# A change to a kernel

A Trainium2 kernel in Tile. Each change is traced through the code before it is run; then its result is given, and at the end why.

## The inputs

From the reference program:

~~~python
kernel_name = 'mk_macaron_d2_jaxref_r8_055f7f'
~~~

The reference program's inputs, by name, type and shape:

~~~text
L0_attn_x: float32 [4, 512, 128]
L0_attn_w_qkv: float32 [128, 384]
L0_attn_w_proj: float32 [128, 128]
L0_attn_b_proj: float32 [128]
L0_ffn_g1: float32 [128]
L0_ffn_Wq: float32 [128, 128]
L0_ffn_Wdkv: float32 [128, 64]
L0_ffn_Wuk: float32 [64, 128]
L0_ffn_Wuv: float32 [64, 128]
L0_ffn_Wo: float32 [128, 128]
L0_ffn_g2: float32 [128]
L0_ffn_gate_w: float32 [128, 8]
L0_ffn_w1: float32 [8, 128, 256]
L0_ffn_w2: float32 [8, 256, 128]
L1_attn_ln1_g: float32 [4, 128]
L1_attn_ln1_b: float32 [4, 128]
L1_attn_Wq: float32 [4, 128, 256]
L1_attn_bq: float32 [4, 256]
L1_attn_Wk: float32 [4, 128, 256]
L1_attn_bk: float32 [4, 256]
L1_attn_w_g: float32 [4, 256, 1]
L1_attn_Wp: float32 [4, 256, 256]
L1_attn_bp: float32 [4, 256]
L1_attn_Wf: float32 [4, 256, 128]
L1_attn_bf: float32 [4, 128]
L1_attn_ln2_g: float32 [4, 128]
L1_attn_ln2_b: float32 [4, 128]
L1_attn_W1: float32 [4, 128, 512]
L1_attn_b1: float32 [4, 512]
L1_attn_W2: float32 [4, 512, 128]
L1_attn_b2: float32 [4, 128]
L1_ffn_Wr: float32 [8, 128]
L1_ffn_Wqkv: float32 [8, 128, 384]
L1_ffn_Wo: float32 [8, 128, 128]
~~~

## The kernel

This version passes the check below. Parts that the changes do not touch are left out, as marked.

~~~python
from contextlib import ExitStack, contextmanager
import concourse.bass as bass
import concourse.tile as tile
from concourse import mybir
from concourse._compat import with_exitstack
from concourse.masks import make_causal_mask, make_identity
F32 = mybir.dt.float32
BF16 = mybir.dt.bfloat16
AF = mybir.ActivationFunctionType
ALU = mybir.AluOpType
AX = mybir.AxisListType
P = 128
B = 4
NC = 4
T = NC * P
NG = 4
NH = 16
HD = P // NH
GAP, LAG = 8, 2
NE = 8
FH = 2
KSEL = T // 8
NPAIR = NE // 2
DEPTH = 4
NROT = 64
HROT = NROT // 2
AT_T, AT_G, YG = P + NROT, P + NROT + 1, P + NROT + 1 + NE
NEG = -1.0e30
ROW_BF, ROW_B2, ROW_N = 0, 128, 256
COL_G1, COL_B1, COL_G2, COL_B2, COL_BP, COL_BH, COL_BQK, COL_N = 0, 1, 2, 3, 4, 6, 10, 14
@with_exitstack
# ... lines 32 to 38 stand in the diff
        with ExitStack() as st:
            for name, n in split.items():
                psum[name] = st.enter_context(tc.tile_pool(name=f"ps_{name}", bufs=n, space=bass.MemoryType.PSUM))
            ring["of"] = list(split)[:1]
            yield
    def bank():
        name = ring["of"][ring["at"] % len(ring["of"])]
        ring["at"] += 1
        return psum[name].tile([P, T], F32, tag=name, name="bank")
    X = const.tile([P, B, NC, P], F32, name="X")
# ... lines 49 to 75 stand in the diff
    places = const.tile([P, T], F32, name="places")
# ... lines 77 to 84 stand in the diff
            out=before,
            in_=ones[:, 0 : NE * NE].rearrange("p (e f) -> p e f", f=NE),
            pattern=[[1, NE], [-1, NE]],
            compare_op=ALU.is_gt,
# ... lines 89 to 92 left out
        nc.gpsimd.iota(
            slots, pattern=[[1, KSEL]], base=1, channel_multiplier=0, allow_small_or_imprecise_dtypes=True
# ... lines 95 to 99 left out
        for r in range(NPAIR):
            for i in range(2):
                nc.gpsimd.memset(mine[i * KSEL : (i + 1) * KSEL, r, 2 * r + i : 2 * r + i + 1], 1.0)
    def in_turn(runs):
        t = 0
        while runs:
            for start, run in list(runs):
                if start <= t and next(run, 0) == 0:
                    runs.remove((start, run))
            t += 1
    last_root = [None]
    def rsqrt(src, n):
# ... lines 112 to 114 left out
    def moments(src):
        st = small.tile([P, NC, 6], F32, name="st")
# ... lines 117 to 122 left out
    def ln_stats(src, eps):
        mv = moments(src)
        v = small.tile([P, NC], F32, name="v")
        nc.gpsimd.tensor_scalar(v, mv[:, :, 1], eps, None, ALU.add)
        return mv, rsqrt(v, NC)
    def ln_apply(dst, src, stats):
        mv, r = stats
        for c in range(NC):
            nc.vector.tensor_scalar(
                dst[:, c, :], src[:, c, :], mv[:, c, 0:1], r[:, c : c + 1], ALU.subtract, ALU.mult
            )
    def layernorm(dst, src, eps):
        ln_apply(dst, src, ln_stats(src, eps))
    def rms_stats(src, eps):
        mv = moments(src)
        v = small.tile([P, NC], F32, name="v")
        nc.vector.tensor_tensor(v, mv[:, :, 0], mv[:, :, 0], ALU.mult)
        nc.vector.scalar_tensor_tensor(v, v, eps, mv[:, :, 1], ALU.add, ALU.add)
        return rsqrt(v, NC)
    def rms_apply(dst, src, r):
        for c in range(NC):
            nc.vector.tensor_scalar(dst[:, c, :], src[:, c, :], r[:, c : c + 1], None, ALU.mult)
    def transposed(src):
        ps = bank()
        for c in range(NC):
            nc.tensor.transpose(ps[:, c * P : (c + 1) * P], src[:, c, :], ident)
        return ps
    def by_chunk(ps):
# ... lines 151 to 179 stand in the diff
            for i in range(2):
                nc.vector.memset(qAs[i], 0.0)
                nc.vector.memset(kAs[i], 0.0)
                nc.sync.dma_start(kAs[i][HD : P : 32, :, :], ones[0:4, :].unsqueeze(1).to_broadcast([4, NG, T]))
            PER = NG * NC
            mixed = set()
            class Task:
                def __init__(self, part, b, k):
                    self.part, self.b, self.k = part, b, k
                    self.causal = part != "full"
                    i = k % 2
                    self.qA, self.kA, self.vA = qAs[i], kAs[i], vAs[i]
                    self.ready = False
                def prepare(self):
                    b = self.b
                    while self.part == "full" and (0, b) not in mixed:
                        yield
                    h = wp.tile([P, NC, P], F32, name="h", bufs=1)
                    hT = wp.tile([P, T], F32, name="hT", bufs=1)
                    s = ln_stats(X[:, b], 1e-5)
                    yield
                    if self.part == "full":
                        ln_apply(h, X[:, b], s)
                        nc.gpsimd.tensor_tensor(
                            X[:, b], X[:, b], late["a_bo"].unsqueeze(1).to_broadcast([P, NC, P]), op=ALU.add
# ... lines 205 to 209 left out
                    else:
# ... lines 211 to 219 left out
                        src = wp.tile([64, T], F32, name="cT", bufs=1)
# ... lines 221 to 242 left out
                def values(self):
# ... lines 244 to 253 left out
                    heads = pv.rearrange("p (u s d) -> p u s d", s=2, d=HD)
# ... lines 255 to 267 left out
                def divided(self, half, oU):
# ... lines 269 to 274 left out
                    nc.vector.tensor_tensor(
                        self.o.rearrange("p c (j u s d) -> p (c j) u s d", u=2, s=2, d=HD)[:, :, half],
                        both[:, :, :, 0, :],
                        r.unsqueeze(3).to_broadcast([P, NC * 4, 2, HD]),
                        ALU.mult,
                    )
                def finish(self, half, oU):
# ... lines 282 to 286 left out
                    oT = wp.tile([P, T], F32, name="oT", bufs=1)
                    nc.scalar.copy(oT, transposed(self.o))
                    yield
                    po = bank()
                    w = late["a_wo"] if self.part == "full" else f_wo
# ... lines 292 to 295 left out
                    dst = (X if self.part == "full" else Y)[:, self.b]
                    nc.vector.tensor_tensor(dst, by_chunk(po), dst, ALU.add)
                    if self.part != "full":
                        background.append(gates(self))
            now = [0]
            background, beside, waiting, mixing = [], [], [], []
            def step_background():
                while background and next(background[0], 0) == 0:
                    background.pop(0)
# ... lines 305 to 312 stand in the diff
            def attention(tasks, loads):
                units = [(t, g, i) for t in tasks for g in range(NG) for i in range(NC)]
                nm, es, acc, later = {}, {}, {}, []
                def rows(t, i):
                    return (i + 1) * P if t.causal else T
                def first(t, i):
                    kc = NC - 1 - i if t.causal else i
                    return (kc * P if t.causal else 0), kc
                def maxima(n, j):
                    t, g, i = units[n]
                    ps = psum["score"].tile([P, T], F32, tag="score", name="score")
# ... lines 324 to 333 left out
                def reduce_max(n, j, ps):
                    t, g, i = units[n]
                    w = rows(t, i)
                    if (t, g) not in nm:
                        nm[t, g] = small.tile([P, NC * 4], F32, name="nm")
# ... lines 339 to 356 left out
                    ps = psum[ring].tile([P, T], F32, tag=ring, name="key")
# ... lines 358 to 366 left out
                def exponent(n, j, ps):
                    q0, _ = first(units[n][0], units[n][2])
# ... lines 369 to 371 left out
                def mask(n, j):
                    q0, _ = first(units[n][0], units[n][2])
# ... lines 374 to 383 left out
                def products(n, part):
                    t, g, i = units[n]
                    q0, kc = first(t, i)
                    mid = q0 + max(256, (T - q0) // 2)
                    lo, hi = (q0, min(mid, T)) if part == 0 else (min(mid, T), T)
                    half = g // 2
                    if g % 2 == 0 and i == 0 and part == 0:
                        acc[t, half] = psum["acc"].tile([P, T], F32, tag="acc", name="acc")
                    if lo < hi:
                        for j in range(4):
                            nc.tensor.matmul(
                                acc[t, half][32 * j : 32 * j + 32, lo:hi],
                                lhsT=t.vA[:, kc, 4 * j + g, :],
                                rhs=es[n][:, j, lo:hi],
                                start=(g % 2 == 0 and i == 0 and part == 0),
                                stop=(g % 2 == 1 and i == NC - 1),
                                skip_group_check=True,
                            )
                    if part == 1:
                        es.pop(n)
                        if g % 2 == 1 and i == NC - 1:
                            oU = wp.tile([P, T], F32, name="oU")
                            nc.scalar.copy(oU, acc.pop((t, half)))
                            background.append(t.finish(half, oU))
                for n in range(len(units) + GAP + LAG):
# ... lines 409 to 412 left out
                    x = n - GAP if 0 <= n - GAP < len(units) else None
                    y = n - GAP - LAG if 0 <= n - GAP - LAG < len(units) else None
                    if n % PER == 1 and n // PER + 1 < len(tasks):
                        t = tasks[n // PER + 1]
# ... lines 417 to 426 stand in the diff
                            reduce_max(s, j, ps)
                        for j, ps in zip(xj, xp):
                            exponent(x, j, ps)
# ... lines 430 to 455 stand in the diff
                for c in range(NC):
                    nc.tensor.matmul(
                        pl[:, c * NE : (c + 1) * NE],
                        lhsT=tT[:, c * P : (c + 1) * P],
                        rhs=f_gate,
# ... lines 461 to 472 stand in the diff
                nc.gpsimd.tensor_tensor(
                    same.rearrange("p c e f -> p c (e f)"),
                    same.rearrange("p c e f -> p c (e f)"),
                    before.rearrange("p e f -> p (e f)").unsqueeze(1).to_broadcast([P, NC, NE * NE]),
# ... lines 477 to 515 stand in the diff
                        for f in range(FH):
                            nc.tensor.matmul(
                                py[:, i * P : (i + 1) * P],
                                lhsT=hids[e][:, f, c * P : (c + 1) * P],
                                rhs=late["f_w2"][:, e, f, :],
                                start=(f == 0),
                                stop=(f == FH - 1),
                            )
                    for i in range(2):
                        c = 2 * k + i
# ... lines 526 to 531 stand in the diff
                yield from hidden(0, 0)
                yield from hidden(0, 1)
                for e in range(NE):
                    for k in range(2):
                        if e + 1 < NE:
                            yield from hidden(e + 1, k)
                        yield from combine(e, k)
                nc.gpsimd.tensor_tensor(acc, acc, Y[:, b], op=ALU.add)
                nc.vector.scalar_tensor_tensor(X[:, b], acc, 0.5, X[:, b], ALU.mult, ALU.add)
                mixed.add((task.k // (2 * B), b))
            parts = ["latent", "full", "latent"]
            tasks = [Task(part, b, B * i + b) for i, part in enumerate(parts) for b in range(B)]
            for _ in tasks[0].prepare():
                pass
            with tc.issue_after(last_root[0]):
                for vA in vAs:
                    nc.gpsimd.memset(vA, 0.0)
# ... lines 549 to 620 stand in the diff
                        r = 2 * k + i
                        for c in range(NC):
# ... lines 623 to 643 stand in the diff
                        e = 2 * r + i
                        nc.tensor.matmul(
                            ps[i * KSEL : (i + 1) * KSEL, 0 : 3 * P],
                            lhsT=xg[:, e * KSEL : (e + 1) * KSEL],
                            rhs=late["m_wqkv"][:, e, :],
# ... lines 649 to 651 left out
                    both = ps[:, 0 : 2 * P].rearrange("p (k n) -> p k n", k=2)
                    halves = both[:, :, 0:NROT].rearrange("p k (h n) -> p k h n", h=2)
                    cos = xs[:, r, P : P + HROT].unsqueeze(1).unsqueeze(1).to_broadcast([P, 2, 2, HROT])
# ... lines 655 to 670 stand in the diff
                for r in range(NPAIR):
                    cols = slice(r * P, (r + 1) * P)
                    nc.tensor.matmul(pscore[:, cols], lhsT=qT[:, cols], rhs=kT[:, cols], start=True, stop=False)
                    nc.tensor.matmul(pscore[:, cols], lhsT=ident_h, rhs=paired, start=False, stop=True)
                nm = small.tile([P, NPAIR], F32, name="nmp")
# ... lines 676 to 682 stand in the diff
                        pscore[:, r * P : (r + 1) * P],
                        AF.Exp,
                        bias=nm[:, r : r + 1],
                        scale=P**-0.5,
                        accum_out=total[:, r : r + 1],
# ... lines 688 to 700 stand in the diff
                for r in range(NPAIR):
# ... lines 702 to 708 stand in the diff
                for e in range(NE):
                    r0 = (e % 2) * KSEL
                    nc.tensor.matmul(
                        pw[r0 : r0 + KSEL, (e // 2) * P : (e // 2 + 1) * P],
                        lhsT=av[:, e * KSEL : (e + 1) * KSEL],
                        rhs=late["m_wo"][:, e, :],
# ... lines 715 to 721 stand in the diff
                for c in range(NC):
                    for r in range(NPAIR):
                        nc.tensor.matmul(
                            po[:, c * P : (c + 1) * P],
                            lhsT=back[:, r, c * P : (c + 1) * P],
                            rhs=xp[:, r, :],
                            start=(r == 0),
                            stop=(r == NPAIR - 1),
                        )
# ... lines 731 to 740 stand in the diff
                in_=ident,
                pattern=[[0, P]],
                compare_op=ALU.is_ge,
                fill=-1.0,
                base=P - 2,
                channel_multiplier=-1,
            )
# ... lines 748 to 755 stand in the diff
                bqk = wp.tile([P, 2 * A], F32, name="bqk")
                nc.sync.dma_start(bqk, a["l_bqk"][i])
                wpT = wp.tile([P, 2, A], F32, name="wpT")
# ... lines 759 to 765 left out
                for _ in range(3):
                    yield
                L = wp.tile([P, P], F32, name="L")
                nc.vector.tensor_scalar(
                    L[:, 0 : P - 1], fold[:, 0 : P - 1], cols[:, COL_G1 : COL_G1 + 1], None, ALU.mult
# ... lines 771 to 773 left out
                ps = bank()
# ... lines 775 to 792 left out
                wa = wp.tile([P, A + P + 1], F32, name="wa")
                nc.vector.tensor_tensor(wa[:, 0:A], ps[:, 0:A], bqk[:, 0:A], ALU.add)
                wk = wp.tile([P, A], F32, name="wk")
                nc.vector.tensor_tensor(wk, ps[:, A : 2 * A], bqk[:, A : 2 * A], ALU.add)
                yield
                ps = bank()
# ... lines 799 to 803 left out
                nc.scalar.copy(wT, by_chunk(ps))
                nc.vector.tensor_tensor(
                    wT[:, :, P - 1], wT[:, :, P - 1], cols[:, COL_BQK : COL_BQK + 4], ALU.add
                )
                yield
                ps = bank()
# ... lines 810 to 813 left out
                nc.vector.tensor_copy(wa[:, A : A + P + 1], ps[:, 0 : P + 1])
                yield
                ps = bank()
                for f in range(2):
                    nc.tensor.matmul(ps[:, 0:P], lhsT=ones[:, 0:P], rhs=bpw[:, f, :], start=(f == 0), stop=(f == 1))
# ... lines 819 to 829 stand in the diff
                    mv = moments(y)
                    v = small.tile([P, NC], F32, name="v")
                    nc.gpsimd.tensor_scalar(v, mv[:, :, 1], 1e-6, None, ALU.add)
                    r = rsqrt(v, NC)
                    yield
                    for c in range(NC):
                        nc.vector.tensor_scalar(
# ... lines 837 to 841 left out
                            ALU.mult,
                        )
                    nc.gpsimd.tensor_tensor(y, y, crow.unsqueeze(1).to_broadcast([P, NC, P]), op=ALU.add)
                    yield
                    hT = wp.tile([P, T], F32, name=f"hT{b}", bufs=1)
                    nc.scalar.copy(hT, transposed(h))
                    yield
                    ss = small.tile([P, NC, 2], F32, name="ss")
                    pq = wp.tile([P, NC, P + 1], F32, name="pq")
                    for c in range(NC):
                        lhsT = hT[:, c * P : (c + 1) * P]
                        pa, pb = bank(), bank()
                        nc.tensor.matmul(pa[:, 0 : A + P + 1], lhsT=lhsT, rhs=wa, start=True, stop=True)
                        nc.tensor.matmul(pb[:, 0:A], lhsT=lhsT, rhs=wk, start=True, stop=True)
# ... lines 856 to 935 left out
                    nc.scalar.activation(
# ... lines 937 to 939 left out
                        scale=cols[:, COL_G2 : COL_G2 + 1],
# ... lines 941 to 943 left out
                    hid = wp.tile([P, 4, T], F32, name="hid")
                    for f in range(4):
                        ps = bank()
                        nc.tensor.matmul(ps, lhsT=w1[:, f * P : (f + 1) * P], rhs=h2T, start=True, stop=True)
                        nc.scalar.activation(hid[:, f, :], ps, AF.Gelu, bias=cols[:, COL_BH + f : COL_BH + f + 1])
                        yield
                    pm = bank()
                    for c in range(NC):
                        for f in range(4):
                            nc.tensor.matmul(
                                pm[:, c * P : (c + 1) * P],
                                lhsT=hid[:, f, c * P : (c + 1) * P],
                                rhs=w2[:, f, :],
                                start=(f == 0),
                                stop=(f == 3),
                            )
                        if c % 2 == 1:
# ... lines 961 to 979 stand in the diff
        return np.asarray(inputs[name])
    d = {"x": get("L0_attn_x")}
    d["f_cols"] = np.stack([get("L0_ffn_g1"), get("L0_ffn_g2")], axis=1)
    d["f_wq"] = get("L0_ffn_Wq")
    d["f_wdkv"] = get("L0_ffn_Wdkv")
    d["f_wuk"] = get("L0_ffn_Wuk")
    d["f_wuv"] = get("L0_ffn_Wuv")
    d["f_wo"] = get("L0_ffn_Wo")
    d["f_gate"] = get("L0_ffn_gate_w")
    d["f_w1"] = get("L0_ffn_w1")
    d["f_w2"] = get("L0_ffn_w2")
    w = get("L0_attn_w_qkv")
    d["a_wq"] = w[:, 0:P]
    d["a_wk"] = w[:, P : 2 * P]
    d["a_wv"] = w[:, 2 * P : 3 * P]
    d["a_wo"] = get("L0_attn_w_proj")
    d["a_bo"] = get("L0_attn_b_proj")
    d["m_wr"] = get("L1_ffn_Wr").T
    d["m_wqkv"] = get("L1_ffn_Wqkv")
    half = NROT // 2
    d["m_wo"] = get("L1_ffn_Wo")
# ... lines 1001 to 1003 left out
    d["m_trig"] = np.concatenate([cos, sin, np.arange(T, dtype=f32)[:, None]], axis=1)
# ... lines 1005 to 1033 left out
~~~

## The check

Each version is built for the chip and then run in the instruction-level simulator with its race detector on. The run must end, and the outputs must be finite and agree with the reference within bounds. A version can fail by a data race, a semaphore race, a deadlock, NaN or inf, wrong values, a read of memory that it has not written, or a refusal by the build. The simulator fills memory that was never written with NaN and refuses most reads of bytes that still belong to an earlier tile. Tile gives a tile its slot at its first write; tiles of one tag take their slots in the order in which the code first writes them, while other ready work may be reordered; a deadlock over slots is found when the kernel is built.

## Change 1, to the kernel above

~~~diff
--- before.py
+++ after.py
@@ -32,7 +32,7 @@
 def tile_macaron(ctx: ExitStack, tc: tile.TileContext, a: dict, out: bass.AP):
     nc = tc.nc
     const = ctx.enter_context(tc.tile_pool(name="const", bufs=1))
-    small = ctx.enter_context(tc.tile_pool(name="small", bufs=4))
+    small = ctx.enter_context(tc.tile_pool(name="small", bufs=10))
     psum, ring = {}, {"of": [], "at": 0}
     @contextmanager
     def banks(**split):
@@ -49,27 +49,17 @@
     Y = const.tile([P, B, NC, P], F32, name="Y")
     for b in range(B):
         nc.sync.dma_start(X[:, b], a["x"][b].rearrange("(c p) d -> p c d", p=P))
-    def load(name, shape, src, eng=nc.scalar):
-        t = const.tile(shape, F32, name=f"sb_{name}")
-        eng.dma_start(t, src)
+    def load(name, shape, src, pool):
+        t = pool.tile(shape, F32, name=f"sb_{name}", bufs=1)
+        nc.scalar.dma_start(t, src)
         return t
-    f_cols = load("f_cols", [P, 2], a["f_cols"])
-    f_wdkv = load("f_wdkv", [P, 64], a["f_wdkv"])
-    f_wq = load("f_wq", [P, P], a["f_wq"])
-    f_wuk = load("f_wuk", [64, P], a["f_wuk"])
-    f_wuv = load("f_wuv", [64, P], a["f_wuv"])
-    f_wo = load("f_wo", [P, P], a["f_wo"])
-    f_gate = load("f_gate", [P, NE], a["f_gate"])
     ident = const.tile([P, P], F32, name="ident")
     make_identity(nc, ident)
     mhalf = const.tile([P, 8], F32, name="mhalf")
     nc.gpsimd.memset(mhalf, -0.5)
     ones = const.tile([P, T], F32, name="ones")
     nc.gpsimd.memset(ones, 1.0)
-    zeros = const.tile([4, T], F32, name="zeros")
-    nc.vector.memset(zeros, 0.0)
     ident_h = const.tile([P, P], BF16, name="ident_h")
-    causal = const.tile([P, T], F32, name="causal")
     paired = const.tile([P, P], BF16, name="paired")
     before = const.tile([P, NE, NE], F32, name="before")
     slots = const.tile([P, KSEL], F32, name="slots")
@@ -77,8 +67,6 @@
     mine = const.tile([P, NPAIR, NE], F32, name="mine")
     def constants():
         nc.gpsimd.tensor_copy(ident_h, ident)
-        nc.gpsimd.memset(causal, 0.0)
-        make_causal_mask(nc, causal[:, T - P : T], mask_val=NEG)
         make_causal_mask(nc, paired, mask_val=NEG)
         nc.gpsimd.memset(paired[KSEL:P, 0:KSEL], NEG)
         nc.gpsimd.affine_select(
@@ -151,29 +139,41 @@
         return ps.rearrange("p (c d) -> p c d", d=P)
     late = {}
     def load_late(names):
-        for name, shape, src in names:
-            t = const.tile(shape, F32, name=f"sb_{name}")
+        for name, shape, src, pool in names:
+            t = pool.tile(shape, F32, name=f"sb_{name}", bufs=1)
             tc.keep_in_program_order(nc.sync.dma_start(t, src))
             late[name] = t
-    mixture_loads = [
-        ("f_w1", [P, NE, FH * P], a["f_w1"].rearrange("e d f -> d e f")),
-        ("f_w2", [P, NE, FH, P], a["f_w2"].rearrange("e (h p) d -> p e h d", p=P)),
-    ]
-    full_loads = [(n, [P, P], a[n]) for n in ("a_wq", "a_wk", "a_wv", "a_wo")]
-    full_loads.append(("a_bo", [P, P], a["a_bo"].partition_broadcast(P)))
     second_loads = [
-        ("m_wr", [P, NE], a["m_wr"]),
-        ("m_wqkv", [P, NE, 3 * P], a["m_wqkv"].rearrange("e i j -> i e j")),
-        ("m_wo", [P, NE, P], a["m_wo"].rearrange("e j i -> j e i")),
-        ("l_cols", [P, DEPTH, COL_N], a["l_cols"]),
-        ("l_rows", [P, DEPTH, ROW_N], a["l_rows"].partition_broadcast(P)),
+        ("m_wr", [P, NE], a["m_wr"], const),
+        ("m_wqkv", [P, NE, 3 * P], a["m_wqkv"].rearrange("e i j -> i e j"), const),
+        ("m_wo", [P, NE, P], a["m_wo"].rearrange("e j i -> j e i"), const),
+        ("l_cols", [P, DEPTH, COL_N], a["l_cols"], const),
+        ("l_rows", [P, DEPTH, ROW_N], a["l_rows"].partition_broadcast(P), const),
     ]
     def first_layer():
         with (
             banks(mix=2, score=3, key=2, acc=1),
-            tc.tile_pool(name="wp", bufs=2) as wp,
-            tc.tile_pool(name="heads", bufs=1) as hp,
+            tc.tile_pool(name="mixture", bufs=2, side="right") as xp,
+            ExitStack() as until_mixed,
         ):
+            wp = until_mixed.enter_context(tc.tile_pool(name="wp", bufs=2, side="right"))
+            hp = until_mixed.enter_context(tc.tile_pool(name="heads", bufs=1, side="right"))
+            f_wq = load("f_wq", [P, P], a["f_wq"], wp)
+            f_wdkv = load("f_wdkv", [P, 64], a["f_wdkv"], wp)
+            f_wuk = load("f_wuk", [64, P], a["f_wuk"], wp)
+            f_wuv = load("f_wuv", [64, P], a["f_wuv"], wp)
+            f_wo = load("f_wo", [P, P], a["f_wo"], wp)
+            f_cols = load("f_cols", [P, 2], a["f_cols"], xp)
+            f_gate = load("f_gate", [P, NE], a["f_gate"], xp)
+            mixture_loads = [
+                ("f_w1", [P, NE, FH * P], a["f_w1"].rearrange("e d f -> d e f"), xp),
+                ("f_w2", [P, NE, FH, P], a["f_w2"].rearrange("e (h p) d -> p e h d", p=P), xp),
+            ]
+            full_loads = [(n, [P, P], a[n], wp) for n in ("a_wq", "a_wk", "a_wv", "a_wo")]
+            full_loads.append(("a_bo", [P, P], a["a_bo"].partition_broadcast(P), wp))
+            zeros = hp.tile([4, T], F32, name="zeros")
+            nc.vector.memset(zeros, 0.0)
+            causal = hp.tile([P, T], F32, name="causal")
             qAs = [hp.tile([P, NG, T], F32, name=f"qA{i}") for i in range(2)]
             kAs = [hp.tile([P, NG, T], F32, name=f"kA{i}") for i in range(2)]
             vAs = [hp.tile([P, NC, NH, 32], F32, name=f"vA{i}") for i in range(2)]
@@ -305,8 +305,8 @@
                 for run in list(beside):
                     if next(run, 0) == 0:
                         beside.remove(run)
-            def step_mixture():
-                if not mixing and waiting:
+            def step_mixture(early):
+                if not early and not mixing and waiting:
                     mixing.append(waiting.pop(0))
                 if mixing and next(mixing[0], 0) == 0:
                     mixing.pop()
@@ -417,10 +417,10 @@
                         background.append(t.prepare())
                         beside.append(t.place())
                     todo, later[:] = later[:], []
-                    mixed_in = bool(mixing or waiting)
                     for part in range(2):
+                        step_mixture(True)
                         sj, xj = (0, 1) if part == 0 else (2, 3), (2, 3) if part == 0 else (0, 1)
-                        ring = "mix" if part == 1 and not mixed_in else "key"
+                        ring = "mix" if part == 1 and not mixing else "key"
                         sp = [maxima(s, j) for j in sj] if s is not None else []
                         xp = [shifted(x, j, ring) for j in xj] if x is not None else []
                         for j, ps in zip(sj, sp):
@@ -430,26 +430,22 @@
                         if x is not None and units[x][0].causal:
                             mask(x, xj[0])
                         if y is not None:
-                            for k in range(2) if mixed_in and part == 0 else () if mixed_in else (part,):
-                                products(y, k)
+                            products(y, part)
                         if part == 0:
                             for f in todo:
                                 f()
-                        if part == 1 or not mixed_in or n % 2 == 0:
-                            step_background()
-                        if part == 1:
-                            for _ in range(2):
-                                step_mixture()
+                        step_background()
+                        step_mixture(False)
                     if s is not None and units[s][2] == NC - 1:
                         later.append(lambda t=units[s][0], g=units[s][1]: place_maxima(t, g))
             def gates(task):
                 b = task.b
                 s = rms_stats(Y[:, b], 1e-6)
                 yield
-                h = wp.tile([P, NC, P], F32, name="h", bufs=1)
+                h = xp.tile([P, NC, P], F32, name="h", bufs=1)
                 rms_apply(h, Y[:, b], s)
                 yield
-                tT = wp.tile([P, T], F32, name="tT")
+                tT = xp.tile([P, T], F32, name="tT")
                 nc.scalar.activation(tT, transposed(h), AF.Copy, scale=f_cols[:, 1:2])
                 yield
                 pl = bank()
@@ -461,12 +457,12 @@
                         start=True,
                         stop=True,
                     )
-                lg = wp.tile([P, NC, NE], F32, name="lg")
+                lg = xp.tile([P, NC, NE], F32, name="lg")
                 nc.vector.tensor_copy(lg, pl[:, 0 : NC * NE].rearrange("p (c e) -> p c e", e=NE))
                 mine = lg.unsqueeze(3).to_broadcast([P, NC, NE, NE])
                 theirs = lg.unsqueeze(2).to_broadcast([P, NC, NE, NE])
-                more = wp.tile([P, NC, NE, NE], F32, name="more", bufs=1)
-                same = wp.tile([P, NC, NE, NE], F32, name="same", bufs=1)
+                more = xp.tile([P, NC, NE, NE], F32, name="more", bufs=1)
+                same = xp.tile([P, NC, NE, NE], F32, name="same", bufs=1)
                 nc.vector.tensor_tensor(more, theirs, mine, ALU.is_gt)
                 nc.vector.tensor_tensor(same, theirs, mine, ALU.is_equal)
                 yield
@@ -477,39 +473,40 @@
                     op=ALU.mult,
                 )
                 nc.gpsimd.tensor_tensor(more, more, same, op=ALU.add)
-                top = wp.tile([P, NC], F32, name="top")
+                top = xp.tile([P, NC], F32, name="top")
                 nc.vector.tensor_reduce(top, lg, axis=AX.X, op=ALU.max)
                 nc.vector.tensor_tensor(lg, lg, top.unsqueeze(2).to_broadcast([P, NC, NE]), ALU.subtract)
                 yield
-                rank = wp.tile([P, NC, NE], F32, name="rank")
+                rank = xp.tile([P, NC, NE], F32, name="rank")
                 nc.vector.tensor_reduce(rank, more, axis=AX.X, op=ALU.add)
-                ex = wp.tile([P, NC, NE], F32, name="ex")
+                ex = xp.tile([P, NC, NE], F32, name="ex")
                 nc.scalar.activation(ex, lg, AF.Exp)
                 waiting.append(experts(task, tT, rank, ex))
             def experts(task, tT, rank, ex):
                 b = task.b
-                comb = wp.tile([P, NC, NE], F32, name="comb")
+                comb = xp.tile([P, NC, NE], F32, name="comb")
                 nc.vector.scalar_tensor_tensor(comb, rank, 1.5, ex, ALU.is_lt, ALU.mult)
-                s = wp.tile([P, NC], F32, name="s")
+                s = xp.tile([P, NC], F32, name="s")
                 nc.vector.tensor_reduce(s, comb, axis=AX.X, op=ALU.add)
                 nc.vector.tensor_scalar(s, s, 2.0, None, ALU.mult)
-                rs = wp.tile([P, NC], F32, name="rs")
+                rs = xp.tile([P, NC], F32, name="rs")
                 nc.vector.reciprocal(rs, s)
                 nc.vector.tensor_tensor(comb, comb, rs.unsqueeze(2).to_broadcast([P, NC, NE]), ALU.mult)
-                acc = wp.tile([P, NC, P], F32, name="sum")
+                acc = xp.tile([P, NC, P], F32, name="sum")
                 hids, yes = {}, {}
                 def hidden(e, f):
                     if f == 0:
-                        hids[e] = wp.tile([P, FH, T], F32, name="hid")
+                        hids[e] = xp.tile([P, FH, T], F32, name="hid")
                     ph = bank()
                     nc.tensor.matmul(ph, lhsT=late["f_w1"][:, e, f * P : (f + 1) * P], rhs=tT, start=True, stop=True)
-                    th = wp.tile([P, T], F32, name="th")
+                    th = xp.tile([P, T], F32, name="th")
                     nc.scalar.activation(th, ph, AF.Tanh, scale=0.5)
+                    yield
                     nc.vector.scalar_tensor_tensor(hids[e][:, f, :], th, 1.0, ph, ALU.add, ALU.mult)
                     yield
                 def combine(e, k):
                     if k == 0:
-                        yes[e] = acc if e == 0 else wp.tile([P, NC, P], F32, name="ye")
+                        yes[e] = acc if e == 0 else xp.tile([P, NC, P], F32, name="ye")
                     py = bank()
                     for i in range(2):
                         c = 2 * k + i
@@ -526,6 +523,7 @@
                         nc.scalar.activation(
                             yes[e][:, c, :], py[:, i * P : (i + 1) * P], AF.Copy, scale=comb[:, c, e : e + 1]
                         )
+                    yield
                     if k == 1 and e > 0:
                         nc.gpsimd.tensor_tensor(acc, acc, yes[e], op=ALU.add)
                     yield
@@ -549,72 +547,110 @@
                     split = vA.rearrange("p c (u s) k -> p (c u) s k", s=2)
                     for i in range(2):
                         nc.gpsimd.memset(split[:, :, i, 16 * i + HD : 16 * i + 2 * HD], 1.0)
+                nc.gpsimd.memset(causal, 0.0)
+                make_causal_mask(nc, causal[:, T - P : T], mask_val=NEG)
                 constants()
             for g in range(NG):
                 tasks[0].spread(g, nc.scalar)
             tasks[0].values()
             attention(tasks, {0: mixture_loads, PER: full_loads, 2 * PER: second_loads})
+            while background or beside:
+                step_mixture(True)
+                step_background()
+                step_mixture(False)
+            until_mixed.close()
             ring["of"] = ["mix", "key", "score"]
-            while background or beside or waiting or mixing:
-                step_background()
-                step_mixture()
-    def chosen_attention():
-        with tc.tile_pool(name="moa", bufs=2) as wp, tc.tile_pool(name="top", bufs=1) as tp:
-            m_yg = [tp.tile([P, NC, YG], F32, name=f"m_yg{b}") for b in range(B)]
+            top["pool"] = ctx.enter_context(tc.tile_pool(name="top", bufs=1))
+            picked = {}
+            first = choose(list(range(B - 1)), picked)
+            while waiting or mixing:
+                step_mixture(True)
+                step_mixture(False)
+                if all((1, b) in mixed for b in range(B - 1)):
+                    next(first, 0)
+            for _ in first:
+                pass
+            return picked
+    top = {}
+    def choose(batches, picked):
+        tp = top["pool"]
+        n = NE * len(batches)
+        sg = tp.tile([P, NC, B * NE], F32, name="gates")[:, :, 0:n]
+        lg = tp.tile([P, NC, B * NE], F32, name="lgs")[:, :, 0:n]
+        ygs = []
+        for i, b in enumerate(batches):
+            yg = tp.tile([P, NC, YG], F32, name="yg", bufs=B)
+            ygs.append(yg)
+            nc.sync.dma_start(yg[:, :, P:AT_G], a["m_trig"].rearrange("(c p) j -> p c j", p=P))
+            s = ln_stats(X[:, b], 1e-5)
+            yield
+            ln_apply(yg[:, :, 0:P], X[:, b], s)
+            yield
+            yT = tp.tile([P, T], F32, name="yT")
+            nc.scalar.copy(yT, transposed(yg[:, :, 0:P]))
+            yield
             pl = bank()
-            for b in range(B):
-                yg = m_yg[b]
-                nc.sync.dma_start(yg[:, :, P:AT_G], a["m_trig"].rearrange("(c p) j -> p c j", p=P))
-                layernorm(yg[:, :, 0:P], X[:, b], 1e-5)
-                yT = wp.tile([P, T], F32, name="yT")
-                nc.scalar.copy(yT, transposed(yg[:, :, 0:P]))
+            for c in range(NC):
+                nc.tensor.matmul(
+                    pl[:, c * NE : (c + 1) * NE], lhsT=yT[:, c * P : (c + 1) * P], rhs=late["m_wr"], start=True, stop=True
+                )
+            nc.vector.tensor_copy(
+                lg[:, :, i * NE : (i + 1) * NE], pl[:, 0 : NC * NE].rearrange("p (c e) -> p c e", e=NE)
+            )
+            yield
+        ez = tp.tile([P, NC, B * NE], F32, name="ez")[:, :, 0:n]
+        nc.scalar.activation(ez, lg, AF.Abs)
+        nc.scalar.activation(ez, ez, AF.Exp, scale=-1.0)
+        nc.vector.scalar_tensor_tensor(sg, lg, 0.0, ez, ALU.is_ge, ALU.max)
+        nc.vector.tensor_scalar(ez, ez, 1.0, None, ALU.add)
+        nc.vector.reciprocal(ez, ez)
+        nc.vector.tensor_tensor(sg, sg, ez, ALU.mult)
+        yield
+        pr = bank()
+        for c in range(NC):
+            nc.tensor.transpose(pr[0:n, c * P : (c + 1) * P], sg[:, c, :], ident)
+        left = tp.tile([B * NE, T], F32, name="left", bufs=3)[0:n]
+        nc.vector.tensor_copy(left, pr[0:n, :])
+        for i, yg in enumerate(ygs):
+            nc.gpsimd.tensor_copy(yg[:, :, AT_G : AT_G + NE], sg[:, :, i * NE : (i + 1) * NE])
+        yield
+        for i in range(KSEL // 8):
+            m8 = tp.tile([B * NE, 8], F32, name="m8", bufs=2)[0:n]
+            nc.vector.max(m8, left)
+            nxt = tp.tile([B * NE, T], F32, name="left", bufs=3)[0:n]
+            nc.vector.match_replace(out=nxt, in_to_replace=m8, in_values=left, imm_value=-1.0)
+            left = nxt
+            if i % 2 == 1:
+                yield
+        sel = tp.tile([B * NE, T], F32, name="left", bufs=3)[0:n]
+        nc.vector.tensor_scalar(sel, left, 0.0, None, ALU.is_lt)
+        slot = tp.tile([B * NE, T], F32, name="left", bufs=3)[0:n]
+        nc.vector.tensor_tensor_scan(slot, ones[0:n, :], sel, 0.0, ALU.mult, ALU.add)
+        nc.vector.tensor_tensor(slot, slot, sel, ALU.mult)
+        yield
+        pt = bank()
+        for c in range(NC):
+            nc.tensor.transpose(pt[:, c * n : (c + 1) * n], slot[:, c * P : (c + 1) * P], ident[0:n, 0:n])
+        byt = tp.tile([P, NC, B * NE], F32, name="byt", bufs=2)[:, :, 0:n]
+        nc.vector.tensor_copy(byt, pt[:, 0 : NC * n].rearrange("p (c r) -> p c r", c=NC))
+        for i, b in enumerate(batches):
+            picked[b] = ygs[i], byt[:, :, i * NE : (i + 1) * NE]
+    def second_layer(first):
+        with (
+            banks(one=8),
+            tc.tile_pool(name="moa", bufs=1) as mp,
+            tc.tile_pool(name="add", bufs=2) as wp,
+            tc.tile_pool(name="one", bufs=1) as hp,
+        ):
+            def heads(b, yg, byt):
+                pick = mp.tile([P, NC, NE, KSEL], F32, name="pick")
                 for c in range(NC):
-                    at = c * 32 + b * NE
-                    nc.tensor.matmul(
-                        pl[:, at : at + NE], lhsT=yT[:, c * P : (c + 1) * P], rhs=late["m_wr"], start=True, stop=True
-                    )
-            n = NC * 32
-            ez = tp.tile([P, n], F32, name="ez")
-            nc.scalar.activation(ez, pl[:, 0:n], AF.Abs)
-            nc.scalar.activation(ez, ez, AF.Exp, scale=-1.0)
-            gates = tp.tile([P, NC, 32], F32, name="gates")
-            flat = gates.rearrange("p c r -> p (c r)")
-            nc.vector.scalar_tensor_tensor(flat, pl[:, 0:n], 0.0, ez, ALU.is_ge, ALU.max)
-            nc.vector.tensor_scalar(ez, ez, 1.0, None, ALU.add)
-            nc.vector.reciprocal(ez, ez)
-            nc.vector.tensor_tensor(flat, flat, ez, ALU.mult)
-            pr = bank()
-            for c in range(NC):
-                nc.tensor.transpose(pr[0:32, c * P : (c + 1) * P], gates[:, c, :], ident)
-            left = tp.tile([32, T], F32, name="sg")
-            nc.vector.tensor_copy(left, pr[0:32, :])
-            for b in range(B):
-                nc.gpsimd.tensor_copy(m_yg[b][:, :, AT_G : AT_G + NE], gates[:, :, b * NE : (b + 1) * NE])
-            for i in range(KSEL // 8):
-                m8 = tp.tile([32, 8], F32, name="m8", bufs=2)
-                nc.vector.max(m8, left)
-                nxt = tp.tile([32, T], F32, name="left", bufs=2)
-                nc.vector.match_replace(out=nxt, in_to_replace=m8, in_values=left, imm_value=-1.0)
-                left = nxt
-            sel = tp.tile([32, T], F32, name="sel")
-            nc.vector.tensor_scalar(sel, left, 0.0, None, ALU.is_lt)
-            slot = tp.tile([32, T], F32, name="slot")
-            nc.vector.tensor_tensor_scan(slot, ones[0:32, :], sel, 0.0, ALU.mult, ALU.add)
-            nc.vector.tensor_tensor(slot, slot, sel, ALU.mult)
-            pt = bank()
-            for c in range(NC):
-                nc.tensor.transpose(pt[:, c * 32 : (c + 1) * 32], slot[:, c * P : (c + 1) * P], ident[0:32, 0:32])
-            byt = tp.tile([P, NC, 32], F32, name="byt")
-            nc.vector.tensor_copy(byt, pt[:, 0:n].rearrange("p (c r) -> p c r", c=NC))
-            def stream(b):
-                pick = wp.tile([P, NC, NE, KSEL], F32, name="pick")
-                for c in range(NC):
-                    at = byt[:, c, b * NE : (b + 1) * NE].unsqueeze(2).to_broadcast([P, NE, KSEL])
+                    at = byt[:, c, :].unsqueeze(2).to_broadcast([P, NE, KSEL])
                     nc.vector.tensor_tensor(
                         pick[:, c], at, slots.unsqueeze(1).to_broadcast([P, NE, KSEL]), ALU.is_equal
                     )
                 yield
-                xs = wp.tile([P, NPAIR, YG], F32, name="xs")
+                xs = mp.tile([P, NPAIR, YG], F32, name="xs", bufs=2)
                 for k in range(2):
                     ps = bank().rearrange("p (i n) -> p i n", i=2)
                     for i in range(2):
@@ -623,21 +659,21 @@
                             nc.tensor.matmul(
                                 ps[:, i, 0:YG],
                                 lhsT=pick[:, c, 2 * r : 2 * r + 2, :].rearrange("p e s -> p (e s)"),
-                                rhs=m_yg[b][:, c, :],
+                                rhs=yg[:, c, :],
                                 start=(c == 0),
                                 stop=(c == NC - 1),
                             )
                     (nc.scalar.copy if k else nc.vector.tensor_copy)(xs[:, 2 * k : 2 * k + 2, :], ps[:, :, 0:YG])
                     yield
-                xg = wp.tile([P, T], F32, name="xg")
+                xg = mp.tile([P, T], F32, name="xg")
                 nc.scalar.copy(xg, transposed(xs[:, :, 0:P]))
                 own = small.tile([P, NPAIR, NE], F32, name="own")
                 nc.gpsimd.tensor_tensor(own, xs[:, :, AT_G : AT_G + NE], mine, op=ALU.mult)
                 gate = small.tile([P, NPAIR], F32, name="gate")
                 nc.vector.tensor_reduce(gate, own, axis=AX.X, op=ALU.add)
                 yield
-                qk = wp.tile([P, NPAIR, 2, P], F32, name="qk")
-                v = wp.tile([P, NPAIR, P], F32, name="v")
+                qk = mp.tile([P, NPAIR, 2, P], F32, name="qk")
+                v = mp.tile([P, NPAIR, P], F32, name="v", bufs=2)
                 for r in range(NPAIR):
                     ps = bank()
                     for i in range(2):
@@ -655,16 +691,16 @@
                     sin = xs[:, r, P + HROT : P + NROT].unsqueeze(1).to_broadcast([P, 2, HROT])
                     turned = qk[:, r, :, 0:NROT].rearrange("p k (h n) -> p k h n", h=2)
                     nc.vector.tensor_tensor(turned, halves, cos, ALU.mult)
-                    other = wp.tile([P, 2, 2, HROT], F32, name="other")
+                    other = mp.tile([P, 2, 2, HROT], F32, name="other", bufs=2)
                     nc.vector.scalar_tensor_tensor(other[:, :, 0, :], halves[:, :, 1, :], -1.0, sin, ALU.mult, ALU.mult)
                     nc.vector.tensor_tensor(other[:, :, 1, :], halves[:, :, 0, :], sin, ALU.mult)
                     nc.scalar.copy(qk[:, r, :, NROT:P], both[:, :, NROT:P])
                     nc.scalar.copy(v[:, r, :], ps[:, 2 * P : 3 * P])
                     nc.gpsimd.tensor_tensor(turned, turned, other, op=ALU.add)
                     yield
-                qT = wp.tile([P, T], F32, name="qT")
+                qT = mp.tile([P, T], F32, name="qT")
                 nc.scalar.copy(qT, transposed(qk[:, :, 0, :]))
-                kT = wp.tile([P, T], F32, name="kT")
+                kT = mp.tile([P, T], F32, name="kT")
                 nc.vector.tensor_copy(kT, transposed(qk[:, :, 1, :]))
                 yield
                 pscore = bank()
@@ -676,7 +712,7 @@
                 nc.vector.tensor_reduce(nm, by_chunk(pscore), axis=AX.X, op=ALU.max, negate=True)
                 nc.vector.tensor_scalar(nm, nm, P**-0.5, None, ALU.mult)
                 total = small.tile([P, NPAIR], F32, name="totalp")
-                e_ = wp.tile([P, NPAIR, P], F32, name="e_")
+                e_ = mp.tile([P, NPAIR, P], F32, name="e_")
                 for r in range(NPAIR):
                     nc.scalar.activation(
                         e_[:, r, :],
@@ -688,13 +724,13 @@
                     )
                 rt = small.tile([P, NPAIR], F32, name="rtp")
                 nc.vector.reciprocal(rt, total)
-                back = wp.tile([P, NPAIR, T], F32, name="back")
+                back = mp.tile([P, NPAIR, T], F32, name="back")
                 for r in range(NPAIR):
                     nc.vector.tensor_scalar(
                         back[:, r, :], places, xs[:, r, AT_T : AT_T + 1], gate[:, r : r + 1], ALU.is_equal, ALU.mult
                     )
                 yield
-                eT = wp.tile([P, NPAIR, P], F32, name="eT")
+                eT = mp.tile([P, NPAIR, P], F32, name="eT")
                 nc.vector.tensor_copy(eT, by_chunk(transposed(e_)))
                 yield
                 pav = bank()
@@ -702,7 +738,7 @@
                     nc.tensor.matmul(
                         pav[:, r * P : (r + 1) * P], lhsT=v[:, r, :], rhs=eT[:, r, :], start=True, stop=True
                     )
-                av = wp.tile([P, T], F32, name="av")
+                av = mp.tile([P, T], F32, name="av")
                 nc.scalar.copy(av, pav)
                 yield
                 pw = bank()
@@ -715,7 +751,7 @@
                         start=True,
                         stop=True,
                     )
-                xp = wp.tile([P, NPAIR, P], F32, name="xp")
+                xp = mp.tile([P, NPAIR, P], F32, name="xp")
                 nc.vector.tensor_tensor(xp, by_chunk(pw), rt.unsqueeze(2).to_broadcast([P, NPAIR, P]), ALU.mult)
                 yield
                 po = bank()
@@ -731,10 +767,7 @@
                     if c % 2 == 1:
                         yield
                 nc.vector.scalar_tensor_tensor(X[:, b], by_chunk(po), 0.5, X[:, b], ALU.mult, ALU.add)
-            in_turn([(4 * b, stream(b)) for b in range(B)])
-    def additive_attention():
-        A = 2 * P
-        with tc.tile_pool(name="add", bufs=2) as wp, tc.tile_pool(name="one", bufs=1) as hp:
+            A = 2 * P
             fold = hp.tile([P, P], F32, name="fold")
             nc.gpsimd.affine_select(
                 out=fold,
@@ -748,8 +781,10 @@
             hs = [hp.tile([P, NC, P], F32, name=f"hs{b}") for b in range(B)]
             for b in range(B):
                 nc.gpsimd.memset(hs[b][:, :, P - 1 : P], 1.0)
-            ready = {}
+            ready, entered = {}, [-1] * B
             def weights(i):
+                while i > 1 and min(entered) < i - 1:
+                    yield
                 cols = late["l_cols"][:, i, :]
                 wqk = wp.tile([P, 2 * A], F32, name="wqk")
                 nc.sync.dma_start(wqk, a["l_wqk"][i])
@@ -819,11 +854,14 @@
                 crow = wp.tile([P, P], F32, name="crow")
                 nc.vector.tensor_tensor(crow, ps[:, 0:P], late["l_rows"][:, i, ROW_BF : ROW_BF + P], ALU.add)
                 ready[i] = wa, wk, wT, wpf, crow, w1, w2
-            def stream(b):
+            def additive(b):
                 layernorm(Y[:, b], X[:, b], 1e-5)
                 y = Y[:, b]
                 h = hs[b]
                 for i in range(DEPTH):
+                    while i not in ready:
+                        yield
+                    entered[b] = i
                     wa, wk, wT, wpf, crow, w1, w2 = ready[i]
                     cols = late["l_cols"][:, i, :]
                     yield
@@ -961,19 +999,32 @@
                             yield
                     nc.vector.tensor_tensor(y, by_chunk(pm), y, ALU.add)
                 nc.gpsimd.tensor_tensor(X[:, b], X[:, b], y, op=ALU.add)
-            for _ in weights(0):
-                pass
-            STEPS = 23
-            runs = [(STEPS // B * b, stream(b)) for b in range(B)]
-            runs += [(STEPS * (i - 1) + 15, weights(i)) for i in range(1, DEPTH)]
-            in_turn(runs)
-    first_layer()
-    with banks(one=8):
-        chosen_attention()
-        additive_attention()
-        chosen_attention()
-    for b in range(B):
-        nc.sync.dma_start(out[b].rearrange("(c p) d -> p c d", p=P), X[:, b])
+            APART = 6
+            turn = [0, 0]
+            slots_of = [first, {}]
+            done = set()
+            def life(b):
+                for k in range(2):
+                    while b not in slots_of[k]:
+                        yield
+                    while turn[0] < turn[1]:
+                        yield
+                    turn[1] = turn[0] + APART
+                    yield from heads(b, *slots_of[k][b])
+                    if k == 0:
+                        yield from additive(b)
+                        done.add(b)
+                nc.sync.dma_start(out[b].rearrange("(c p) d -> p c d", p=P), X[:, b])
+            def slots_when_done(batches):
+                while not done.issuperset(batches):
+                    yield
+                yield from choose(batches, slots_of[1])
+            runs = [choose([B - 1], slots_of[0])] + [weights(i) for i in range(DEPTH)] + [life(b) for b in range(B)]
+            runs += [slots_when_done(list(range(B - 1))), slots_when_done([B - 1])]
+            while runs:
+                runs = [r for r in runs if next(r, 0) != 0]
+                turn[0] += 1
+    second_layer(first_layer())
 def _layout(np, inputs):
     f32 = np.float32
     def get(name):
~~~

### Trace

1. Inventory, in diff order.
 - `small` goes from 4 to 10 buffers. `load` takes a pool. `zeros` and `causal` move to `hp`.
 - `load_late` takes a pool. `first_layer` opens `mixture`, `wp` and `heads` on the right side, with weights inside them.
 - `step_mixture(early)` steps once on each side of a half-unit. Ring "mix" is used when `mixing` is empty, and `products` runs on each part.
 - `gates`/`experts` tiles move to `xp`, and yields are added after Tanh and in `combine`.
 - `causal` is filled just before `constants()`. `until_mixed.close()` comes before the tail. Pool `top` (bufs=1) opens and `choose` runs beside the last mixtures.
 - `choose` is a generator with tags gates, lgs, yg(4), yT, ez, left(3), m8(2), byt(2).
 - `second_layer` merges heads (`moa`, bufs=1), `add` and `one`. `weights` waits on `entered`. `life(b)` is spaced by APART=6, and `slots_when_done` runs `choose` twice more.

2. Initial writes. `zeros` is memset immediately after its tile. `causal` is memset in full and then masked before `attention` is traced. `f_cols`, `f_gate` and the other weights are DMA-written by `load` before any printed use. `mixture_loads` come at n=0, ahead of the experts. Each is written before it is read.

3. Does the "mix" ring hold two users? `ring = "mix" if part == 1 and not mixing`. `bank()` also draws from mix, so tile dependencies order the two users. `ph` now lives across one yield, and one mixture runs at a time with 2 banks. The background can take the other bank, and `ph`'s next reader needs only `th` and `hids[e]`. Its release does not depend on a later mix bank, so this closes.

4. Pools. `wp` and `hp` close when `background` and `beside` are empty. The remaining `experts` use `xp`, `late["f_w1"]`, `late["f_w2"]`, `Y` and `ones`, all still open. `top` is on the left above `small`, while `xp` is on the right. Top comes to yg 4*3216=12864, left 6144, yT 2048 and about 2.6 KiB more, near 24 KiB. `moa` is pick 8192, xs 6432, back 8192 and others, near 46 KiB. The total with `add` cannot be formed, because its lines 856 to 935 are left out.

5. Do single-buffer `moa` tiles collide between heads 6 turns apart? Turns within `heads`: pick written 0, last read 2. xs written 1, last read 9. xg 3 to 7. qk 4 to 8. v 4 to 11 (two buffers). qT/kT 8 to 9. e_ 9 to 10. back 9 to 14. xp 12 to 14. The next head's back comes at 15, after 14. Its qk comes at 10, after 8. Its xs at 7 has the second buffer, and the third at 13 follows 9. Each new tile follows its predecessor's last read in trace order.

6. Operand checks in `choose`. GpSimd copies `sg`, which is SBUF. Vector reads `pl`, `pr` and `pt` as its only PSUM inputs. `lg` is copied out of PSUM before the Vector op that also reads `ez`. Transposes write `pr[0:24]` or `pr[0:8]` from partition 0. `ones[0:n]` matches `sel`. All are legal.

7. First uses of `choose`. `first` covers batches 0, 1, 2 and is drained in `for _ in first: pass`. Only then does `choose([B - 1])` begin, so those two never interleave. It takes turns 0-3 (batch), 4 (ez), 5 (left), 6-9 (eight rounds), 10 (slot), 11 (byt). Slots for b=3 exist at turn 11.

8. Starts of `life`: `turn[1] = turn[0] + APART` gives life(0) at 0, life(1) at 6, life(2) at 12 and life(3) at 18. Could life(3) fall further behind life(2)? `additive` only adds `while i not in ready`. `weights(i)` for i>1 waits for `min(entered)`, which depends on the last life. Such waits hold the leaders and leave the gap at 6 or smaller. Every stream's own step count is equal. So life(3) adds itself to `done` at most 6 turns after life(2).

9. Second uses of `choose`. Call A `choose([0,1,2], slots_of[1])`, which starts at turn T when life(2) is done. Call B `choose([3], slots_of[1])`, which starts at T+6 or earlier. Do they share tags? Both call `tp.tile(...)` on the same lines in `top`, with bufs=1 for gates, lgs, yT and ez.
 - A: batch 0 takes T to T+3, with the lg slice written at T+3. Batch 1 takes T+4 to T+7, with lg at T+7. Batch 2 takes T+8 to T+11, with lg at T+11. `activation(ez, lg, AF.Abs)` is at T+12.
 - B: yg and ln_stats T+6, ln_apply T+7, yT T+8, lg T+9, `activation(ez, lg, AF.Abs)` T+10.

10. yT first. The order is A1 at T+6, B at T+8, A2 at T+10. B's yT is released by B's transposed-gate matmuls at T+9, which need only a PSUM bank out of 8. A2 then gets its slot, so yT closes. yg in order A0, A1, B, A2 finds four slots whose first-pass readers all precede `done`, and it also closes.

11. lgs. A's tile has the only slot since T+3. It is released after its last readers, the Abs activation and `scalar_tensor_tensor(sg, lg, 0.0, ez, ...)` at T+12. B's first write of its lgs tile (T+9) must wait for those two instructions.

12. ez. Tiles of one tag are first written in code order, and B's ez (T+10) is ahead of A's (T+12). B's first write reads B's lg, which waits for A's lgs release. A's release needs A's Abs activation, whose output is A's ez, queued behind B's ez. The chain is A.ez after B.ez, B.ez after B.lg, B.lg after release of A.lg, and release of A.lg after A.ez. It closes on itself. Can reordering open it? No other ready work frees the `lgs` slot, since that tag has one buffer.

13. Does a smaller gap escape? With gap 0, A is still listed first: A.lg is first at T+3, B.lg follows in the same turn, and B.ez comes at T+4, still before T+12. For every gap from 0 to 6 the lgs order is A, B and the ez order is B, A. Only a gap of 8 or more would put A.ez first, and step 8 excludes that. gates shows the same inversion.

14. Weighing. Writes before reads, operand rules, and the `moa` distances close. The space sum is open. The opposed orders of `lgs` and `ez` follow from the generator turn counts and do not depend on engine timing. A slot deadlock found while building is the expected first failure.

Verdict before the run: it deadlocks (chance of passing: 14 in 100).

### Result

The version deadlocked.

~~~text
DeadlockException: Deadlock detected!
Tile lgs_15132 (needed by I-15191, InstTensorCopy from kernel.py::597) is waiting for a slot of tag 'lgs' (without tag= or offset=, a tile's tag is its name) of pool 'top' (bufs=1); all of that tag's slots are held by lgs_15042.
If the tiles on a line above must be live at the same time, raise bufs= for their tag or give some of them another tag.
  line 1081, in kernel: with tile.TileContext(nc) as tc:
~~~

## Trying a fix

Steps 9 to 12 found it: two second-pass `choose` calls interleave in `top`. `lgs_15042` is the three-batch call's tile, and `lgs_15132`, first written by `I-15191`, is the last batch's. The calls can run in sequence, which also covers `ez` and `gates` without more space.

~~~diff
--- before.py
+++ after.py
@@ -1016,10 +1016,11 @@
                         done.add(b)
                 nc.sync.dma_start(out[b].rearrange("(c p) d -> p c d", p=P), X[:, b])
-            def slots_when_done(batches):
-                while not done.issuperset(batches):
-                    yield
-                yield from choose(batches, slots_of[1])
+            def slots_when_done():
+                for batches in (list(range(B - 1)), [B - 1]):
+                    while not done.issuperset(batches):
+                        yield
+                    yield from choose(batches, slots_of[1])
             runs = [choose([B - 1], slots_of[0])] + [weights(i) for i in range(DEPTH)] + [life(b) for b in range(B)]
-            runs += [slots_when_done(list(range(B - 1))), slots_when_done([B - 1])]
+            runs.append(slots_when_done())
             while runs:
                 runs = [r for r in runs if next(r, 0) != 0]
~~~

One generator now exhausts the first call before it starts the second, so every tag of `top` is written and read in one consistent order. Batch 3's call takes about twelve turns, while `life(3)` is spaced 18 turns behind `life(0)`, so it should have its slots in time. No buffer is added. The risk left is a fault the deadlock hid, in the tiles of `add` or a bound on values; that weighs moderately. Chance of passing: 83 in 100.

The patched version passed the check.

The run confirms that running the two calls in sequence cures the fault for the check; the patched version was not run on a chip. It tests neither the smallest sufficient change nor a second buffer. The patch gives up the overlap of the last batch's `choose` with the first three's, and keeps the rest of the change. Giving `lgs` a second buffer was another place to mend, likely enough by the turn counts.

## Why change 1 failed

The deciding rule is the stated Tile behaviour: tiles of one tag are first written in code order, and a single-buffer tag hands on its slot only after the last use of the tile that holds it. Before the change, `chosen_attention` selected for all four batches in one straight run without a yield, so no second set of selection tiles could be written in between.

On a chip. The build stops while the instructions are being ordered, so no program exists and nothing reaches a chip.

The trace in hindsight. The forecast of a deadlock was right and so was its cause. Steps 9, 11 and 12 decided it, and their turn counts recount correctly. Step 13's bound of 8 also holds, and its remark on `gates` is true: B writes it at T+10, A at T+12.

Step 10 is false in "B's transposed-gate matmuls at T+9": they are the router matmuls with `rhs=late["m_wr"]`; the gates are transposed only after `ez`.

Step 2's "`mixture_loads` come at n=0" rested on left-out lines. Step 4 left the space sum open; the patched version, which changes no buffer count and no tile's shape, settles that the space suffices. Step 4 is also wrong to list `ones` among what the remaining `experts` use: the printed `experts` does not read it, and it does use `X`, which is open too. The conclusion there stands.

To carry over. When generators that share a pool are made to interleave, list for each tag whose slots the two can fill between them, a single-buffer tag first of all, the turn of first write and of last read in both, and look for two tags whose first-write orders are opposed while one tile's release depends on the other tag.
